# A change to a kernel

A Trainium2 kernel in Tile for eight cores. Each change is traced through the code before it is run; then its result is given, and at the end why.

## The inputs

From the reference program:

~~~python
kernel_name = 'mk_seq_preln_d1_jaxref_r8_4b14d4'
_drawn_inputs = setup_float32
def setup_float32(seed: int=0):
    np.random.seed(seed)
    _w = jnp.asarray
    def _L0_attn_setup():
        import jax, jax.numpy as jnp
        import numpy as np
        HEADS = 16
        def _fm(t):
            return jax.nn.elu(t) + 1.0
        key = jax.random.key(0)
        ks = jax.random.split(key, 9)
        B, N, D = (4, 1024, 128)
        s = 1.0 / np.sqrt(D)
        return {'x': jax.random.normal(ks[0], (B, N, D), dtype=jnp.float32), 'wq': jax.random.normal(ks[1], (D, D), dtype=jnp.float32) * s, 'bq': jnp.zeros((D,), dtype=jnp.float32), 'wk': jax.random.normal(ks[2], (D, D), dtype=jnp.float32) * s, 'bk': jnp.zeros((D,), dtype=jnp.float32), 'wv': jax.random.normal(ks[3], (D, D), dtype=jnp.float32) * s, 'bv': jnp.zeros((D,), dtype=jnp.float32), 'wo': jax.random.normal(ks[4], (D, D), dtype=jnp.float32) * s, 'bo': jnp.zeros((D,), dtype=jnp.float32)}
    _L0_attn_in = _L0_attn_setup()
    def _L0_ffn_setup():
        import jax, jax.numpy as jnp
        import numpy as np
        B, S, D, E, F = (2, 256, 128, 8, 512)
        key = jax.random.key(0)
        ks = jax.random.split(key, 4)
        return {'hidden_states': jax.random.normal(ks[0], (B, S, D), dtype=jnp.float32), 'Wr': jax.random.normal(ks[1], (D, E), dtype=jnp.float32) * (1.0 / np.sqrt(D)), 'W1': jax.random.normal(ks[2], (E, D, F), dtype=jnp.float32) * (1.0 / np.sqrt(D)), 'b1': jnp.zeros((E, F), dtype=jnp.float32), 'W2': jax.random.normal(ks[3], (E, F, D), dtype=jnp.float32) * (1.0 / np.sqrt(F)), 'b2': jnp.zeros((E, D), dtype=jnp.float32)}
    _L0_ffn_in = _L0_ffn_setup()
    _d = {'L0_attn_x': _L0_attn_in['x'], 'L0_attn_wq': _L0_attn_in['wq'], 'L0_attn_bq': _L0_attn_in['bq'], 'L0_attn_wk': _L0_attn_in['wk'], 'L0_attn_bk': _L0_attn_in['bk'], 'L0_attn_wv': _L0_attn_in['wv'], 'L0_attn_bv': _L0_attn_in['bv'], 'L0_attn_wo': _L0_attn_in['wo'], 'L0_attn_bo': _L0_attn_in['bo'], 'L0_ffn_Wr': _L0_ffn_in['Wr'], 'L0_ffn_W1': _L0_ffn_in['W1'], 'L0_ffn_b1': _L0_ffn_in['b1'], 'L0_ffn_W2': _L0_ffn_in['W2'], 'L0_ffn_b2': _L0_ffn_in['b2']}
    _x0 = _d['L0_attn_x']
    _d['L0_attn_x'] = jax.random.normal(jax.random.fold_in(jax.random.key(0), 1), (4, 512, 128), dtype=_x0.dtype)
    del _x0
    return _d
def setup_float32(seed=0):
    import zlib
    import numpy as np
    out = dict(_drawn_inputs(seed))
    spreads = {'L0_attn_bq': (0.0, 2.0),
     'L0_attn_bk': (0.0, 2.0),
     'L0_attn_bv': (0.0, 0.1),
     'L0_attn_bo': (0.0, 0.1),
     'L0_ffn_b1': (0.0, 0.314),
     'L0_ffn_b2': (0.0, 0.1)}
    factors = {}
    for name, (base, spread) in spreads.items():
        noise = np.random.default_rng([zlib.crc32(name.encode()), seed]).standard_normal(out[name].shape)
        drawn = base * np.exp(spread * noise) if base else spread * noise
        out[name] = jnp.asarray(drawn.astype(out[name].dtype))
    for name, factor in factors.items():
        out[name] = (out[name] * factor).astype(out[name].dtype)
    return out
def setup_inputs():
    return {k: jnp.asarray(v).astype(jnp.bfloat16) for k, v in setup_float32(0).items()}
~~~

## The kernel

This version passes the check below.

~~~python
from concourse import bass, libnrt, mybir
F32 = mybir.dt.float32
BF = mybir.dt.bfloat16
U32 = mybir.dt.uint32
I32 = mybir.dt.int32
ACT = mybir.ActivationFunctionType
ALU = mybir.AluOpType
AX = mybir.AxisListType
ENG = mybir.EngineType
CAP = 64
def input_shard_spec():
    return {"L0_attn_x": (("core_a", "core_b"), None, None)}
def kernel(tc, ins, outs):
    nc = tc.nc
    out = outs[0]
    W = {k.replace("L0_attn_", "").replace("L0_ffn_", ""): v[tuple(slice(None) for _ in v.shape)] for k, v in ins.items()}
    V, S, T, G, Y = nc.vector, nc.scalar, nc.tensor, nc.gpsimd, nc.sync
    with tc.sbuf_pool(name="sb", bufs=1) as sb, tc.psum_pool(name="ps", bufs=1) as ps:
        def st(shape, dt=BF, name=None):
            return sb.tile(shape, dt, name=name, tag=name)
        def bank(b, shape, name, dt=F32):
            return ps.tile(shape, dt, name=name, tag=f"b{b}")
        with tc.manual_schedule(engines={ENG.PE, ENG.Activation, ENG.DVE, ENG.Pool, ENG.SP}):
            body(tc, nc, W, V, S, T, G, Y, st, bank, out)
def body(tc, nc, W, V, S, T, G, Y, st, bank, out):
    xa = st([128, 4, 128], name="xa")
    wkvq = st([128, 384], name="wkvq")
    wr = st([128, 8], name="wr")
    wo = st([128, 128], name="wo")
    bo = st([128, 1], name="bo")
    w1 = st([128, 8, 512], name="w1")
    w2 = st([128, 8, 512], name="w2")
    bkq = st([128, 256], name="bkq")
    b1 = st([128, 512], name="b1")
    b2 = st([128, 128], name="b2")
    BO = st([128, 264], name="BO")
    row = st([128, 2, 8], name="row")
    vb1 = st([128, 256], name="vb1")
    Y.dma_start(out=xa[:], in_=W["x"][0].rearrange("(p j) d -> p j d", j=4))
    S.dma_start(out=wkvq[:, 0:128], in_=W["wk"])
    ones = st([128, 128], name="ones")
    eights = st([128, 128], name="eights")
    V.memset(ones[:], 1.0)
    V.memset(bkq[:], 0.0)
    V.memset(bkq[0:2, :], 1.0)
    ones4 = ones[:].unsqueeze(1).broadcast_to([128, 4, 128])
    Y.dma_start(out=bkq[0:1, 0:128], in_=W["bk"].unsqueeze(0))
    S.dma_start(out=wkvq[:, 128:256], in_=W["wv"])
    S.preload_act_table_set("natural_log_exp_and_others")
    Y.dma_start(out=wkvq[:, 256:384], in_=W["wq"])
    Y.dma_start(out=bkq[0:1, 128:256], in_=W["bq"].unsqueeze(0))
    Y.dma_start(out=wo[:], in_=W["wo"])
    Y.dma_start(out=wr[:], in_=W["Wr"])
    Y.dma_start(out=w1[:], in_=W["W1"].rearrange("e d f -> d e f"))
    Y.dma_start(out=w2[:], in_=W["W2"].rearrange("e (p c) d -> p e (c d)", c=4))
    epsc = st([128, 1], F32, name="epsc")
    epsz = st([128, 1], F32, name="epsz")
    neg1 = st([128, 1], F32, name="neg1")
    V.memset(epsc[:], 1e-5)
    V.memset(neg1[:], -1.0)
    V.memset(epsz[:], 1e-6)
    CW = st([128, 272], name="CW")
    C, ident = CW[:, 0:128], CW[:, 128:256]
    G.affine_select(ident, ones[:], [[-1, 128]], ALU.is_equal, 0.0, base=0, channel_multiplier=1)
    G.dma_start(out=vb1[:, 0:128], in_=W["bv"].unsqueeze(0).broadcast_to([128, 128]))
    G.dma_start(out=bo[:], in_=W["bo"].unsqueeze(1))
    hpl = G.partition_id() % 2
    G.memset(vb1[:, 128:256], 1.0)
    bm = st([128, 128], name="bm")
    bmt = st([128, 128], name="bmt")
    G.affine_select(bmt[:].rearrange("p (a b) -> p a b", b=8), ones[:].rearrange("p (a b) -> p a b", b=8),
                    [[-8, 16], [0, 8]], ALU.is_ge, 0.0, base=0, channel_multiplier=1)
    G.affine_select(bm[:].rearrange("p (a b) -> p a b", b=8), bmt[:].rearrange("p (a b) -> p a b", b=8),
                    [[8, 16], [0, 8]], ALU.is_ge, 0.0, base=7, channel_multiplier=-1)
    every = [st([128, 8, 128], name=f"every{t}") for t in range(2)]
    V.tensor_scalar(C, ident, 1.0 / 128, None, ALU.subtract)
    V.memset(eights[:], 8.0)
    for t in range(2):
        V.memset(every[t][:], 0.0)
    def spin(b, n, k=4):
        warm = bank(b, [128, 512], f"warm{nc.next_id()}")
        for _ in range(n):
            T.matmul(warm[:, 0:128 * k], ones[:], ones4[:, 0:k, :], start=True, stop=True)
    pT = [bank((1, 5)[g], [128, 2, 128], f"pT{g}", BF) for g in range(2)]
    pcwk = bank(0, [128, 128], "pcwk")
    pbk = bank(2, [128, 128], "pbk")
    pcwv = bank(6, [128, 256], "pcwv")
    wc = st([128, 384], name="wc")
    bk1 = st([128, 128], F32, name="bk1")
    stt = st([128, 4, 6], F32, name="stt")
    mv = st([128, 4, 2], F32, name="mv")
    lnv = st([128, 4], F32, name="lnv")
    rs = st([128, 4], F32, name="rs")
    rso = st([128, 2], name="rso")
    xT = st([128, 4, 128], name="xT")
    xoT = st([128, 2, 128], name="xoT")
    u1 = st([128, 4, 128], F32, name="u1")
    ek = st([128, 4, 128], name="ek")
    kf = st([128, 4, 128], name="kf")
    vs = st([128, 4, 128], name="vs")
    spin(7, 4, 4)
    spin(7, 1, 3)
    for j in range(2):
        T.transpose(pT[0][:, j, :], xa[:, j, :], ident)
    T.matmul(pcwk[:], C, wkvq[:, 0:128], start=True, stop=True)
    for j in range(2):
        T.transpose(pT[1][:, j, :], xa[:, 2 + j, :], ident)
    T.matmul(pbk[:], ones[:], bkq[:, 0:128], start=True, stop=True)
    spin(7, 1, 1)
    for j in range(2):
        V.bn_stats(stt[:, j, :], xa[:, j, :])
    for j in range(2):
        V.bn_aggr(mv[:, j, :], stt[:, j, :])
    V.tensor_copy(xT[:, 0:2, :], pT[0][:])
    S.copy(wc[:, 0:128], pcwk[:])
    S.activation(lnv[:, 0:2], mv[:, 0:2, 1], ACT.Ln, bias=epsc[:], scale=1.0)
    S.copy(bk1[:], pbk[:])
    S.activation(rs[:, 0:2], lnv[:, 0:2], ACT.Exp, scale=-0.5)
    S.copy(xT[:, 2:4, :], pT[1][:])
    for j in range(2, 4):
        V.bn_stats(stt[:, j, :], xa[:, j, :])
    for j in range(2, 4):
        V.bn_aggr(mv[:, j, :], stt[:, j, :])
    S.activation(lnv[:, 2:4], mv[:, 2:4, 1], ACT.Ln, bias=epsc[:], scale=1.0)
    S.activation(rs[:, 2:4], lnv[:, 2:4], ACT.Exp, scale=-0.5)
    pkk = [bank((3, 4)[g], [128, 2, 128], f"pkk{g}") for g in range(2)]
    pv = [bank((0, 2)[g], [128, 2, 128], f"pv{g}") for g in range(2)]
    pwT = bank(1, [128, 128], "pwT", BF)
    woT = st([128, 128], name="woT")
    for i in range(2):
        T.matmul(pkk[0][:, i, :], xT[:, i, :], wc[:, 0:128], start=True, stop=True)
    T.matmul(pcwv[:], C, wkvq[:, 128:384], start=True, stop=True)
    for i in range(2):
        T.matmul(pkk[1][:, i, :], xT[:, 2 + i, :], wc[:, 0:128], start=True, stop=True)
    T.transpose(pwT[:], wo[:], ident)
    G.tensor_copy(xoT[:], xT[:, bass.ds(hpl, 2, step=2), :])
    G.tensor_copy(rso[:], rs[:, bass.ds(hpl, 2, step=2)])
    def k_in(j):
        V.scalar_tensor_tensor(u1[:, j, :], pkk[j // 2][:, j % 2, :], rs[:, j:j + 1], bk1[:], ALU.mult, ALU.add)
    def k_exp(g):
        S.activation(ek[:, 2 * g:2 * g + 2, :], u1[:, 2 * g:2 * g + 2, :], ACT.Exp, bias=neg1[:], scale=1.0)
    def k_out(E, g):
        sl = slice(2 * g, 2 * g + 2)
        E.scalar_tensor_tensor(kf[:, sl, :], ek[:, sl, :], 1.0, u1[:, sl, :], ALU.min, ALU.max)
    k_in(0)
    k_in(1)
    V.tensor_copy(wc[:, 256:384], pcwv[:, 128:256])
    S.copy(wc[:, 128:256], pcwv[:, 0:128])
    k_exp(0)
    for j in range(4):
        T.matmul(pv[j // 2][:, j % 2, :], xT[:, j, :], wc[:, 128:256], start=True, stop=True)
    k_in(2)
    k_in(3)
    prs = bank(1, [128, 2, 128], "prs")
    V.tensor_copy(woT[:], pwT[:])
    for t in range(2):
        T.matmul(prs[:, t, :], rso[:, t:t + 1].broadcast_to([128, 128]), ident, start=True, stop=True)
    xnT = st([128, 2, 128], name="xnT")
    V.tensor_tensor(xnT[:], xoT[:], prs[:], ALU.mult)
    S.activation(vs[:, 0, :], pv[0][:, 0, :], ACT.Copy, scale=rs[:, 0:1])
    k_exp(1)
    V.tensor_scalar(vs[:, 1, :], pv[0][:, 1, :], rs[:, 1:2], None, ALU.mult)
    k_out(V, 0)
    S.activation(vs[:, 2, :], pv[1][:, 0, :], ACT.Copy, scale=rs[:, 2:3])
    S.activation(vs[:, 3, :], pv[1][:, 1, :], ACT.Copy, scale=rs[:, 3:4])
    pset = bank(6, [128, 8], "pset")
    T.matmul(pset[:], C, wr[:], start=True, stop=True)
    pq = bank(5, [128, 2, 128], "pq")
    T.matmul(pq[:], bkq[:, 128:256], ones4[:, 0:2, :], start=True, stop=False)
    T.matmul(pq[:], wc[:, 256:384], xnT[:], start=False, stop=True)
    V.tensor_copy(CW[:, 256:264], pset[:])
    k_out(V, 1)
    V.tensor_tensor(CW[:, 264:272], pset[:], CW[:, 256:264], ALU.subtract)
    eq_ = st([128, 2, 128], name="eq_")
    qT = st([128, 2, 128], name="qT")
    S.activation(eq_[:], pq[:], ACT.Exp, bias=neg1[:], scale=1.0)
    WO = st([128, 264], name="WO")
    G.memset(BO[:], 0.0)
    G.tensor_copy(WO[:, 128:256], wo[:])
    pk = bank(3, [128, 2, 128], "pk")
    for g in range(2):
        for j in (2 * g, 2 * g + 1):
            T.matmul(pk[:], kf[:, j, :], vb1[:], start=(j == 0), stop=False, skip_group_check=True)
            T.matmul(pk[:, 0, :], kf[:, j, :], vs[:, j, :], start=False, stop=(j == 3), skip_group_check=True)
    pset2 = bank(6, [128, 512], "pset2")
    T.matmul(pset2[0:1, 136:400], bo[:], CW[:, 0:264], start=True, stop=True)
    T.matmul(pset2[:, 0:128], woT[:], CW[:, 0:128], start=True, stop=True)
    T.matmul(pset2[:, 128:136], woT[:], CW[:, 256:264], start=True, stop=False)
    T.matmul(pset2[:, 128:136], woT[:], CW[:, 264:272], start=False, stop=True)
    V.scalar_tensor_tensor(qT[:], eq_[:], 1.0, pq[:], ALU.min, ALU.max)
    BD = st([128, 2, 128], name="BD")
    V.tensor_tensor(BD[:], pk[:], bm[:].unsqueeze(1).broadcast_to([128, 2, 128]), ALU.mult)
    S.copy(BO[0:1, :], pset2[0:1, 136:400])
    S.copy(WO[:, 0:128], pset2[:, 0:128])
    S.copy(WO[:, 256:264], pset2[:, 128:136])
    G.memset(b1[:], 0.0)
    G.dma_start(out=b1[0:8, :], in_=W["b1"])
    G.memset(b2[:], 0.0)
    G.dma_start(out=b2[0:8, :], in_=W["b2"])
    io8 = st([128, 2, 8], U32, name="io8")
    G.iota(io8[:], [[0, 2], [1, 8]], base=0, channel_multiplier=0)
    up = st([128, 128], name="up")
    G.affine_select(up[:], eights[:], [[1, 128]], ALU.is_gt, 0.0, base=0, channel_multiplier=-1)
    G.memset(row[:], 0.0)
    G.iota(row[0:1], [[0, 2], [1, 8]], base=-256, channel_multiplier=0, allow_small_or_imprecise_dtypes=True)
    ohs = st([128, 8, CAP], name="ohs")
    G.affine_select(ohs[:], ones[:, 0:CAP].unsqueeze(1).broadcast_to([128, 8, CAP]), [[1, 8], [0, CAP]], ALU.is_equal, 0.0,
                    base=0, channel_multiplier=-1)
    iosl = st([128, 8, CAP], name="iosl")
    G.iota(iosl[:], [[1, 8], [8, CAP]], base=-256, channel_multiplier=0, allow_small_or_imprecise_dtypes=True)
    iocol = st([128, 4], F32, name="iocol")
    G.iota(iocol[0:CAP, :], [[2, 4]], base=-256, channel_multiplier=8, allow_small_or_imprecise_dtypes=True)
    G.iota(iocol[CAP:128, :], [[2, 4]], base=-255, channel_multiplier=8, allow_small_or_imprecise_dtypes=True)
    p2 = bank(0, [128, 2, 256], "p2")
    pl = bank(6, [128, 2, 8], "pl")
    for t in range(2):
        T.matmul(p2[:, t, :], xoT[:, t, :], CW[:, 0:256], start=(t == 0), stop=False, skip_group_check=True)
    lz = st([128, 2, 128], F32, name="lz")
    zz = st([128, 2, 128], F32, name="zz")
    sc = st([128, 2, 128], name="sc")
    pdn = [bank((5, 1)[t], [128, 2, 128], f"pdn{t}") for t in range(2)]
    for t in range(2):
        T.matmul(pdn[t][:, 1, :], BD[:, 1, :], qT[:, t, :], start=True, stop=True)
        T.matmul(pdn[t][:, 0, :], BD[:, 0, :], qT[:, t, :], start=True, stop=True)
    for t in range(2):
        T.matmul(pl[:, t, :], xoT[:, t, :], CW[:, 256:264], start=(t == 0), stop=False, skip_group_check=True)
        T.matmul(pl[:, t, :], xoT[:, t, :], CW[:, 264:272], start=False, stop=False, skip_group_check=True)
    for t in range(2):
        T.matmul(p2[:, t, :], ones[:], BO[:, 0:256], start=False, stop=False, skip_group_check=True)
        T.matmul(pl[:, t, :], ones[:], BO[:, 256:264], start=False, stop=False, skip_group_check=True)
    spin(4, 1, 4)
    pcm = bank(7, [128, 24], "pcm")
    T.matmul(pcm[:, 0:16], ones[:], row[:].rearrange("p a b -> p (a b)"), start=True, stop=False, skip_group_check=True)
    for t in range(2):
        S.activation(lz[:, t, :], pdn[t][:, 1, :], ACT.Ln, bias=epsz[:], scale=1.0)
    for t in range(2):
        S.activation(zz[:, t, :], lz[:, t, :], ACT.Exp, scale=-1.0)
        V.tensor_tensor(sc[:, t, :], pdn[t][:, 0, :], zz[:, t, :], ALU.mult)
    for t in range(2):
        T.matmul(pl[:, t, :], sc[:, t, :], WO[:, 256:264], start=False, stop=True, skip_group_check=True)
        T.matmul(p2[:, t, :], sc[:, t, :], WO[:, 0:256], start=False, stop=True, skip_group_check=True)
    sq = st([128, 2, 128], name="sq")
    ssq = st([128, 2], F32, name="ssq")
    ln2 = st([128, 2], F32, name="ln2")
    rn2 = st([128, 2], F32, name="rn2")
    hr = st([128, 2], F32, name="hr")
    l8 = st([128, 2, 8], F32, name="l8")
    ix = st([128, 2, 8], U32, name="ix")
    eqn = st([128, 2, 8], name="eqn")
    dl = st([128, 2, 8], F32, name="dl")
    vj = st([128, 2, 8], F32, name="vj")
    v = st([128, 2], F32, name="v")
    vb = st([128, 2], name="vb")
    xn2 = st([128, 2, 128], name="xn2")
    x2s = st([128, 2, 128], F32, name="x2s")
    P = st([128, 2, 8, CAP], name="P")
    PT = st([128, 4, 2, 128], name="PT")
    spin(4, 3, 4)
    for t in range(2):
        S.activation(sq[:, t, :], p2[:, t, 0:128], ACT.Square, accum_out=ssq[:, t:t + 1])
    for t in range(2):
        V.max(l8[:, t, :], pl[:, t, :])
    for t in range(2):
        V.max_index(ix[:, t, :], l8[:, t, :], pl[:, t, :])
    V.tensor_tensor(eqn[:], io8[:], ix[:, :, 0:1].broadcast_to([128, 2, 8]), ALU.is_equal)
    T.matmul(pcm[:, 0:8], up[:], eqn[:, 0, :], start=False, stop=True, skip_group_check=True)
    T.matmul(pcm[:, 8:16], up[:], eqn[:, 1, :], start=False, stop=False, skip_group_check=True)
    T.matmul(pcm[:, 8:16], eights[:], eqn[:, 0, :], start=False, stop=True, skip_group_check=True)
    T.matmul(pcm[:, 16:24], eights[:], eqn[:, 0, :], start=False, stop=False, skip_group_check=True)
    T.matmul(pcm[:, 16:24], eights[:], eqn[:, 1, :], start=False, stop=True, skip_group_check=True)
    S.activation(ln2[:], ssq[:], ACT.Ln, bias=epsc[:], scale=1.0 / 128)
    S.activation(rn2[:], ln2[:], ACT.Exp, scale=-0.5)
    for t in range(2):
        S.activation(xn2[:, t, :], p2[:, t, 0:128], ACT.Copy, scale=rn2[:, t:t + 1])
    S.preload_act_table_set("gelu_and_others")
    for t in range(2):
        V.scalar_tensor_tensor(vj[:, t, :], pcm[:, 8 * t:8 * t + 8], 1.0, eqn[:, t, :], ALU.mult, ALU.mult, accum_out=v[:, t:t + 1])
    for t in range(2):
        V.tensor_scalar(P[:, t], iosl[:], v[:, t:t + 1], None, ALU.is_equal)
    G.tensor_copy(vb[:], v[:])
    pre = [bank(b, [128, 2, 4, CAP], f"pre{b}") for b in (4, 2, 3)]
    def hidden_bias(i, dst):
        for k in range(2):
            c = 2 * (i % 2) + k
            T.matmul(dst[:, k], b1[:, c::4], ohs[:, 4 * (i // 2):4 * (i // 2) + 4, :], start=(k == 0), stop=False, skip_group_check=True)
    def hidden(i, dst, src):
        for k in range(2):
            c = 2 * (i % 2) + k
            for j in range(4):
                e = 4 * (i // 2) + j
                T.matmul(dst[:, k, j, :], w1[:, e, c::4], src[:, e, :], start=False, stop=True, skip_group_check=True)
    def slot_bias(dst, firsts):
        for g in range(4):
            T.matmul(dst[g], ohs[:, 2 * g:2 * g + 2, :].rearrange("p a b -> p (a b)"), b2[:],
                     start=(g in firsts), stop=False, skip_group_check=True)
    def project(q, dst, src, c):
        for j in range(4):
            e = 4 * q + j
            T.matmul(dst[e // 2][CAP * (e % 2):CAP * (e % 2) + CAP, :], src[:, c, j, :], w2[:, e, 128 * c:128 * c + 128],
                     start=False, stop=(c == 3), skip_group_check=True)
    for i in range(3):
        hidden_bias(i, pre[i])
    pg = [bank((5, 1)[q], [128, 4, CAP], f"pg{q}") for q in range(2)]
    xe = st([128, 8, CAP], name="xe")
    for t in range(2):
        for q in range(2):
            T.matmul(pg[q][:], xn2[:, t, :], P[:, t, 4 * q:4 * q + 4, :], start=(t == 0), stop=(t == 1))
    pvr = bank(7, [128, 2, 128], "pvr")
    cm = st([128, 1], F32, name="cm")
    flag = st([1, 1], I32, name="flag")
    V.tensor_reduce(cm[:], pcm[:, 16:24], AX.X, ALU.max)
    V.tensor_scalar(hr[:], rn2[:], 0.5, None, ALU.mult)
    V.tensor_copy(flag[:], cm[0:1, :])
    for t in range(2):
        V.tensor_scalar(dl[:, t, :], pl[:, t, :], l8[:, t, 0:1], hr[:, t:t + 1], ALU.subtract, ALU.mult)
    for q in range(2):
        V.tensor_copy(xe[:, 4 * q:4 * q + 4, :], pg[q][:])
    pre.append(bank(6, [128, 2, 4, CAP], "pre6"))
    hidden_bias(3, pre[3])
    for t in range(2):
        T.matmul(pvr[:, t, :], vb[:, t:t + 1].broadcast_to([128, 128]), ident, start=True, stop=True)
    th = st([128, 2, 8], F32, name="th")
    S.activation(th[:], dl[:], ACT.Tanh)
    fv = nc.values_load(flag[0:1, 0:1], min_val=0, max_val=8 * 256)
    h = [st([128, 4, 4, CAP], name=f"h{q}") for q in range(2)]
    osb = st([128, 4, 128], name="osb")
    poA = bank(5, [128, 2, 128], "poA")
    poB = [bank((1, 4)[g], [128, 128], f"poB{g}") for g in range(2)]
    po = [poA[:, 0, :], poA[:, 1, :], poB[0][:], poB[1][:]]
    for i in range(4):
        hidden(i, pre[i], xe)
        if i < 3:
            S.activation(h[i // 2][:, 2 * (i % 2):2 * (i % 2) + 2], pre[i][:], ACT.Gelu)
    for k in range(2):
        S.activation(h[1][:, 2 + k], pre[3][:, k], ACT.Gelu)
    slot_bias(po, (0, 2, 3))
    for c in range(4):
        project(0, po, h[0], c)
    es = st([128, 2], F32, name="es")
    ta = st([128, 2, 8], F32, name="ta")
    tb = st([128, 2, 8], F32, name="tb")
    pmx = st([128, 2], F32, name="pmx")
    vr = st([128, 2, 128], name="vr")
    def match(g, dst, codes):
        V.tensor_scalar(dst[:, g], codes[:], iocol[:, g:g + 1], None, ALU.is_equal)
    V.tensor_copy(vr[:], pvr[:])
    V.tensor_scalar(ta[:], th[:], -1.0, 1.0, ALU.mult, ALU.add)
    match(0, PT, vr)
    V.reciprocal(ta[:], ta[:])
    match(1, PT, vr)
    V.scalar_tensor_tensor(tb[:], th[:], 1.0, ta[:], ALU.add, ALU.mult)
    match(2, PT, vr)
    V.tensor_reduce(es[:], tb[:], AX.X, ALU.add)
    match(3, PT, vr)
    V.reciprocal(pmx[:], es[:])
    V.tensor_copy(x2s[:], p2[:, :, 128:256])
    V.tensor_copy(osb[:, 0:2, :], poA[:])
    y = st([128, 2, 128], name="y")
    yp = [bank((0, 7)[t], [128, 128], f"yp{t}") for t in range(2)]
    def combine(q, dst, tokens, slots):
        for t in range(2):
            for g in (2 * q, 2 * q + 1):
                T.matmul(dst[t][:], tokens[:, g, t, :], slots[:, g, :], start=(g == 0), stop=(g == 3))
    for c in range(4):
        project(1, po, h[1], c)
    combine(0, yp, PT, osb)
    S.copy(osb[:, 3, :], po[3])
    vq = st([128, 2], F32, name="vq")
    vlo = st([128, 2], F32, name="vlo")
    vqb = st([128, 2], name="vqb")
    def more():
        V.tensor_scalar(vq[:], vq[:], -8.0 * CAP, None, ALU.add)
        V.tensor_scalar(vlo[:], vq[:], -256.0, -2048.0, ALU.is_lt, ALU.mult)
        V.tensor_tensor(vqb[:], vq[:], vlo[:], ALU.add)
        for t in range(2):
            V.tensor_scalar(P[:, t], iosl[:], vq[:, t:t + 1], None, ALU.is_equal)
        xe2 = st([128, 8, CAP], name="xe2")
        pg2 = bank(2, [128, 8, CAP], "pg2")
        for t in range(2):
            T.matmul(pg2[:], xn2[:, t, :], P[:, t], start=(t == 0), stop=(t == 1))
        V.tensor_copy(xe2[:], pg2[:])
        h2 = [st([128, 4, 4, CAP], name=f"h2{q}") for q in range(2)]
        for i in range(4):
            pr = bank((3, 6)[i % 2], [128, 2, 4, CAP], f"pr{i}")
            hidden_bias(i, pr)
            hidden(i, pr, xe2)
            S.activation(h2[i // 2][:, 2 * (i % 2):2 * (i % 2) + 2], pr[:], ACT.Gelu)
        PT2 = st([128, 4, 2, 128], name="PT2")
        vr2 = st([128, 2, 128], name="vr2")
        pv2 = bank(2, [128, 2, 128], "pv2")
        for t in range(2):
            T.matmul(pv2[:, t, :], vqb[:, t:t + 1].broadcast_to([128, 128]), ident, start=True, stop=True)
        V.tensor_copy(vr2[:], pv2[:])
        for g in range(4):
            match(g, PT2, vr2)
        po2 = bank(3, [128, 4, 128], "po2")
        pos = [po2[:, g, :] for g in range(4)]
        slot_bias(pos, (0,))
        for q in range(2):
            for c in range(4):
                project(q, pos, h2[q], c)
        osb2 = st([128, 4, 128], name="osb2")
        V.tensor_copy(osb2[:], po2[:])
        yp2 = [bank((2, 6)[t], [128, 128], f"yp2{t}") for t in range(2)]
        for q in range(2):
            combine(q, yp2, PT2, osb2)
        for t in range(2):
            V.scalar_tensor_tensor(x2s[:, t, :], yp2[t][:], pmx[:, t:t + 1], x2s[:, t, :], ALU.mult, ALU.add)
    with tc.If(fv > 8 * CAP):
        V.tensor_copy(vq[:], v[:])
        with tc.For_i(1, (fv + (8 * CAP - 1)) // (8 * CAP), 1):
            more()
    V.tensor_copy(osb[:, 2, :], po[2])
    combine(1, yp, PT, osb)
    for t in range(2):
        V.scalar_tensor_tensor(y[:, t, :], yp[t][:], pmx[:, t:t + 1], x2s[:, t, :], ALU.mult, ALU.add)
    with tc.collective(replica_groups=[list(range(8))], shared_outs=[every[0][:], every[1][:]], sems=2) as cc:
        for arm in tc.SwitchCoreId([ENG.Pool]):
            r = arm.logical % 8
            root = libnrt.PhysicalAddress.from_phys(
                libnrt.logical_to_physical_core_id(arm.logical - r, arm.node_id_4), node_id=arm.node_id_4)
            mask = libnrt.get_dma_mask_from_physical(arm.pa.phys, root.phys)
            for t in range(2):
                cc.remote_dma(every[t][:, r, :], y[:, t, :], remote_sem=cc.sems[t], pid=root.pnc,
                              routing_id=root.rid, dma_engine_mask=mask)
            if r == 0:
                for t in range(2):
                    cc.wait_inc(cc.sems[t], 96, acquire=[every[t][:]])
    for t in range(2):
        Y.dma_start(out=out.rearrange("b (p t h) d -> t p b (h d)", h=2, t=2)[t],
                    in_=every[t][:].rearrange("p (b h) d -> p b (h d)", h=2))
~~~

## The check

Each version is built for the chip and then run in the instruction-level simulator with its race detector on. The run must end, and the outputs must be finite and agree with the reference within bounds. A version can fail by a data race, a semaphore race, a deadlock, NaN or inf, wrong values, a read of memory that it has not written, or a refusal by the build. The simulator fills memory that was never written with NaN and refuses most reads of bytes that still belong to an earlier tile. Tile gives a tile its slot at its first write; tiles of one tag take their slots in the order in which the code first writes them, while other ready work may be reordered; a deadlock over slots is found when the kernel is built.

## Change 1, to the kernel above

~~~diff
--- before.py
+++ after.py
@@ -43,14 +43,18 @@
     V.memset(ones[:], 1.0)
     V.memset(bkq[:], 0.0)
     V.memset(bkq[0:2, :], 1.0)
+    V.memset(b1[:], 0.0)
+    V.memset(b2[:], 0.0)
     ones4 = ones[:].unsqueeze(1).broadcast_to([128, 4, 128])
     Y.dma_start(out=bkq[0:1, 0:128], in_=W["bk"].unsqueeze(0))
-    S.dma_start(out=wkvq[:, 128:256], in_=W["wv"])
+    S.dma_start(out=wkvq[:, 256:384], in_=W["wq"])
     S.preload_act_table_set("natural_log_exp_and_others")
-    Y.dma_start(out=wkvq[:, 256:384], in_=W["wq"])
     Y.dma_start(out=bkq[0:1, 128:256], in_=W["bq"].unsqueeze(0))
     Y.dma_start(out=wo[:], in_=W["wo"])
     Y.dma_start(out=wr[:], in_=W["Wr"])
+    Y.dma_start(out=wkvq[:, 128:256], in_=W["wv"])
+    Y.dma_start(out=b1[0:8, :], in_=W["b1"])
+    Y.dma_start(out=b2[0:8, :], in_=W["b2"])
     Y.dma_start(out=w1[:], in_=W["W1"].rearrange("e d f -> d e f"))
     Y.dma_start(out=w2[:], in_=W["W2"].rearrange("e (p c) d -> p e (c d)", c=4))
     epsc = st([128, 1], F32, name="epsc")
@@ -72,11 +76,10 @@
                     [[-8, 16], [0, 8]], ALU.is_ge, 0.0, base=0, channel_multiplier=1)
     G.affine_select(bm[:].rearrange("p (a b) -> p a b", b=8), bmt[:].rearrange("p (a b) -> p a b", b=8),
                     [[8, 16], [0, 8]], ALU.is_ge, 0.0, base=7, channel_multiplier=-1)
+    G.memset(BO[:], 0.0)
     every = [st([128, 8, 128], name=f"every{t}") for t in range(2)]
     V.tensor_scalar(C, ident, 1.0 / 128, None, ALU.subtract)
     V.memset(eights[:], 8.0)
-    for t in range(2):
-        V.memset(every[t][:], 0.0)
     def spin(b, n, k=4):
         warm = bank(b, [128, 512], f"warm{nc.next_id()}")
         for _ in range(n):
@@ -93,30 +96,29 @@
     rs = st([128, 4], F32, name="rs")
     rso = st([128, 2], name="rso")
     xT = st([128, 4, 128], name="xT")
+    xs = st([128, 4, 128], name="xs")
     xoT = st([128, 2, 128], name="xoT")
     u1 = st([128, 4, 128], F32, name="u1")
     ek = st([128, 4, 128], name="ek")
     kf = st([128, 4, 128], name="kf")
-    vs = st([128, 4, 128], name="vs")
-    spin(7, 4, 4)
-    spin(7, 1, 3)
+    spin(7, 5, 4)
     for j in range(2):
         T.transpose(pT[0][:, j, :], xa[:, j, :], ident)
     T.matmul(pcwk[:], C, wkvq[:, 0:128], start=True, stop=True)
     for j in range(2):
         T.transpose(pT[1][:, j, :], xa[:, 2 + j, :], ident)
     T.matmul(pbk[:], ones[:], bkq[:, 0:128], start=True, stop=True)
-    spin(7, 1, 1)
+    spin(7, 1, 2)
     for j in range(2):
         V.bn_stats(stt[:, j, :], xa[:, j, :])
     for j in range(2):
         V.bn_aggr(mv[:, j, :], stt[:, j, :])
-    V.tensor_copy(xT[:, 0:2, :], pT[0][:])
+    for g in range(2):
+        V.tensor_copy(xT[:, 2 * g:2 * g + 2, :], pT[g][:])
     S.copy(wc[:, 0:128], pcwk[:])
     S.activation(lnv[:, 0:2], mv[:, 0:2, 1], ACT.Ln, bias=epsc[:], scale=1.0)
     S.copy(bk1[:], pbk[:])
     S.activation(rs[:, 0:2], lnv[:, 0:2], ACT.Exp, scale=-0.5)
-    S.copy(xT[:, 2:4, :], pT[1][:])
     for j in range(2, 4):
         V.bn_stats(stt[:, j, :], xa[:, j, :])
     for j in range(2, 4):
@@ -124,17 +126,16 @@
     S.activation(lnv[:, 2:4], mv[:, 2:4, 1], ACT.Ln, bias=epsc[:], scale=1.0)
     S.activation(rs[:, 2:4], lnv[:, 2:4], ACT.Exp, scale=-0.5)
     pkk = [bank((3, 4)[g], [128, 2, 128], f"pkk{g}") for g in range(2)]
-    pv = [bank((0, 2)[g], [128, 2, 128], f"pv{g}") for g in range(2)]
-    pwT = bank(1, [128, 128], "pwT", BF)
-    woT = st([128, 128], name="woT")
     for i in range(2):
         T.matmul(pkk[0][:, i, :], xT[:, i, :], wc[:, 0:128], start=True, stop=True)
-    T.matmul(pcwv[:], C, wkvq[:, 128:384], start=True, stop=True)
     for i in range(2):
         T.matmul(pkk[1][:, i, :], xT[:, 2 + i, :], wc[:, 0:128], start=True, stop=True)
-    T.transpose(pwT[:], wo[:], ident)
+    T.matmul(pcwv[:, 128:256], C, wkvq[:, 256:384], start=True, stop=True)
+    spin(7, 1, 4)
     G.tensor_copy(xoT[:], xT[:, bass.ds(hpl, 2, step=2), :])
     G.tensor_copy(rso[:], rs[:, bass.ds(hpl, 2, step=2)])
+    for j in range(4):
+        G.tensor_scalar(xs[:, j, :], xa[:, j, :], rs[:, j:j + 1], None, ALU.mult)
     def k_in(j):
         V.scalar_tensor_tensor(u1[:, j, :], pkk[j // 2][:, j % 2, :], rs[:, j:j + 1], bk1[:], ALU.mult, ALU.add)
     def k_exp(g):
@@ -142,67 +143,98 @@
     def k_out(E, g):
         sl = slice(2 * g, 2 * g + 2)
         E.scalar_tensor_tensor(kf[:, sl, :], ek[:, sl, :], 1.0, u1[:, sl, :], ALU.min, ALU.max)
-    k_in(0)
-    k_in(1)
-    V.tensor_copy(wc[:, 256:384], pcwv[:, 128:256])
-    S.copy(wc[:, 128:256], pcwv[:, 0:128])
+    for j in range(4):
+        k_in(j)
+    S.copy(wc[:, 256:384], pcwv[:, 128:256])
     k_exp(0)
-    for j in range(4):
-        T.matmul(pv[j // 2][:, j % 2, :], xT[:, j, :], wc[:, 128:256], start=True, stop=True)
-    k_in(2)
-    k_in(3)
+    k_exp(1)
     prs = bank(1, [128, 2, 128], "prs")
-    V.tensor_copy(woT[:], pwT[:])
-    for t in range(2):
-        T.matmul(prs[:, t, :], rso[:, t:t + 1].broadcast_to([128, 128]), ident, start=True, stop=True)
+    pwT = bank(0, [128, 128], "pwT", BF)
+    woT = st([128, 128], name="woT")
+    pset = bank(2, [128, 8], "pset")
     xnT = st([128, 2, 128], name="xnT")
-    V.tensor_tensor(xnT[:], xoT[:], prs[:], ALU.mult)
-    S.activation(vs[:, 0, :], pv[0][:, 0, :], ACT.Copy, scale=rs[:, 0:1])
-    k_exp(1)
-    V.tensor_scalar(vs[:, 1, :], pv[0][:, 1, :], rs[:, 1:2], None, ALU.mult)
-    k_out(V, 0)
-    S.activation(vs[:, 2, :], pv[1][:, 0, :], ACT.Copy, scale=rs[:, 2:3])
-    S.activation(vs[:, 3, :], pv[1][:, 1, :], ACT.Copy, scale=rs[:, 3:4])
-    pset = bank(6, [128, 8], "pset")
-    T.matmul(pset[:], C, wr[:], start=True, stop=True)
     pq = bank(5, [128, 2, 128], "pq")
-    T.matmul(pq[:], bkq[:, 128:256], ones4[:, 0:2, :], start=True, stop=False)
-    T.matmul(pq[:], wc[:, 256:384], xnT[:], start=False, stop=True)
-    V.tensor_copy(CW[:, 256:264], pset[:])
-    k_out(V, 1)
-    V.tensor_tensor(CW[:, 264:272], pset[:], CW[:, 256:264], ALU.subtract)
     eq_ = st([128, 2, 128], name="eq_")
     qT = st([128, 2, 128], name="qT")
+    WO = st([128, 264], name="WO")
+    for t in range(2):
+        T.matmul(prs[:, t, :], rso[:, t:t + 1].broadcast_to([128, 128]), ident, start=True, stop=True)
+    T.matmul(pq[:], bkq[:, 128:256], ones4[:, 0:2, :], start=True, stop=False)
+    T.matmul(pset[:], C, wr[:], start=True, stop=True)
+    T.transpose(pwT[:], wo[:], ident)
+    V.tensor_tensor(xnT[:], xoT[:], prs[:], ALU.mult)
+    T.matmul(pcwv[:, 0:128], C, wkvq[:, 128:256], start=True, stop=True)
+    T.matmul(pq[:], wc[:, 256:384], xnT[:], start=False, stop=True)
+    k_out(V, 0)
+    S.copy(woT[:], pwT[:])
+    S.copy(wc[:, 128:256], pcwv[:, 0:128])
     S.activation(eq_[:], pq[:], ACT.Exp, bias=neg1[:], scale=1.0)
-    WO = st([128, 264], name="WO")
-    G.memset(BO[:], 0.0)
-    G.tensor_copy(WO[:, 128:256], wo[:])
-    pk = bank(3, [128, 2, 128], "pk")
-    for g in range(2):
-        for j in (2 * g, 2 * g + 1):
-            T.matmul(pk[:], kf[:, j, :], vb1[:], start=(j == 0), stop=False, skip_group_check=True)
-            T.matmul(pk[:, 0, :], kf[:, j, :], vs[:, j, :], start=False, stop=(j == 3), skip_group_check=True)
-    pset2 = bank(6, [128, 512], "pset2")
+    k_out(V, 1)
+    V.tensor_copy(CW[:, 256:264], pset[:])
+    V.tensor_tensor(CW[:, 264:272], pset[:], CW[:, 256:264], ALU.subtract)
+    V.scalar_tensor_tensor(qT[:], eq_[:], 1.0, pq[:], ALU.min, ALU.max)
+    pM = bank(7, [128, 128], "pM")
+    pk0 = bank(4, [128, 128], "pk0")
+    pk1 = bank(3, [128, 128], "pk1")
+    MT = st([128, 128], name="MT")
+    BD = st([128, 2, 128], name="BD")
+    for j in range(4):
+        T.matmul(pM[:], xs[:, j, :], kf[:, j, :], start=(j == 0), stop=(j == 3))
+        if j == 1:
+            for i in range(2):
+                T.matmul(pk1[:], kf[:, i, :], vb1[:, 128:256], start=(i == 0), stop=False)
+    for i in range(2, 4):
+        T.matmul(pk1[:], kf[:, i, :], vb1[:, 128:256], start=False, stop=(i == 3))
+    for i in range(4):
+        T.matmul(pk0[:], kf[:, i, :], vb1[:, 0:128], start=(i == 0), stop=False)
+    S.copy(MT[:], pM[:])
+    V.tensor_tensor(BD[:, 1, :], pk1[:], bm[:], ALU.mult)
+    T.matmul(pk0[:], MT[:], wc[:, 128:256], start=False, stop=True)
+    V.tensor_tensor(BD[:, 0, :], pk0[:], bm[:], ALU.mult)
+    p2 = bank(0, [128, 2, 256], "p2")
+    pl = bank(6, [128, 2, 8], "pl")
+    lz = st([128, 2, 128], F32, name="lz")
+    zz = st([128, 2, 128], F32, name="zz")
+    sc = st([128, 2, 128], name="sc")
+    pset2 = bank(2, [128, 512], "pset2")
     T.matmul(pset2[0:1, 136:400], bo[:], CW[:, 0:264], start=True, stop=True)
     T.matmul(pset2[:, 0:128], woT[:], CW[:, 0:128], start=True, stop=True)
     T.matmul(pset2[:, 128:136], woT[:], CW[:, 256:264], start=True, stop=False)
     T.matmul(pset2[:, 128:136], woT[:], CW[:, 264:272], start=False, stop=True)
-    V.scalar_tensor_tensor(qT[:], eq_[:], 1.0, pq[:], ALU.min, ALU.max)
-    BD = st([128, 2, 128], name="BD")
-    V.tensor_tensor(BD[:], pk[:], bm[:].unsqueeze(1).broadcast_to([128, 2, 128]), ALU.mult)
+    pden = bank(5, [128, 2, 128], "pden")
+    pnum = bank(1, [128, 2, 128], "pnum")
+    for t in range(2):
+        T.matmul(pden[:, t, :], BD[:, 1, :], qT[:, t, :], start=True, stop=True)
+    for t in range(2):
+        T.matmul(p2[:, t, :], xoT[:, t, :], CW[:, 0:256], start=(t == 0), stop=False, skip_group_check=True)
+    for t in range(2):
+        T.matmul(pnum[:, t, :], BD[:, 0, :], qT[:, t, :], start=True, stop=True)
     S.copy(BO[0:1, :], pset2[0:1, 136:400])
     S.copy(WO[:, 0:128], pset2[:, 0:128])
     S.copy(WO[:, 256:264], pset2[:, 128:136])
-    G.memset(b1[:], 0.0)
-    G.dma_start(out=b1[0:8, :], in_=W["b1"])
-    G.memset(b2[:], 0.0)
-    G.dma_start(out=b2[0:8, :], in_=W["b2"])
+    for t in range(2):
+        S.activation(lz[:, t, :], pden[:, t, :], ACT.Ln, bias=epsz[:], scale=1.0)
+        S.activation(zz[:, t, :], lz[:, t, :], ACT.Exp, scale=-1.0)
+    for t in range(2):
+        T.matmul(pl[:, t, :], xoT[:, t, :], CW[:, 256:264], start=(t == 0), stop=False, skip_group_check=True)
+        T.matmul(pl[:, t, :], xoT[:, t, :], CW[:, 264:272], start=False, stop=False, skip_group_check=True)
+    for t in range(2):
+        T.matmul(p2[:, t, :], ones[:], BO[:, 0:256], start=False, stop=False, skip_group_check=True)
+        T.matmul(pl[:, t, :], ones[:], BO[:, 256:264], start=False, stop=False, skip_group_check=True)
+    pcm = bank(7, [128, 24], "pcm")
+    T.matmul(pcm[:, 0:16], ones[:], row[:].rearrange("p a b -> p (a b)"), start=True, stop=False, skip_group_check=True)
+    for t in range(2):
+        V.tensor_tensor(sc[:, t, :], pnum[:, t, :], zz[:, t, :], ALU.mult)
+    for t in range(2):
+        T.matmul(pl[:, t, :], sc[:, t, :], WO[:, 256:264], start=False, stop=True, skip_group_check=True)
+        T.matmul(p2[:, t, :], sc[:, t, :], WO[:, 0:256], start=False, stop=True, skip_group_check=True)
+    G.tensor_copy(WO[:, 128:256], wo[:])
+    G.memset(row[:], 0.0)
+    G.iota(row[0:1], [[0, 2], [1, 8]], base=-256, channel_multiplier=0, allow_small_or_imprecise_dtypes=True)
     io8 = st([128, 2, 8], U32, name="io8")
     G.iota(io8[:], [[0, 2], [1, 8]], base=0, channel_multiplier=0)
     up = st([128, 128], name="up")
     G.affine_select(up[:], eights[:], [[1, 128]], ALU.is_gt, 0.0, base=0, channel_multiplier=-1)
-    G.memset(row[:], 0.0)
-    G.iota(row[0:1], [[0, 2], [1, 8]], base=-256, channel_multiplier=0, allow_small_or_imprecise_dtypes=True)
     ohs = st([128, 8, CAP], name="ohs")
     G.affine_select(ohs[:], ones[:, 0:CAP].unsqueeze(1).broadcast_to([128, 8, CAP]), [[1, 8], [0, CAP]], ALU.is_equal, 0.0,
                     base=0, channel_multiplier=-1)
@@ -211,34 +243,6 @@
     iocol = st([128, 4], F32, name="iocol")
     G.iota(iocol[0:CAP, :], [[2, 4]], base=-256, channel_multiplier=8, allow_small_or_imprecise_dtypes=True)
     G.iota(iocol[CAP:128, :], [[2, 4]], base=-255, channel_multiplier=8, allow_small_or_imprecise_dtypes=True)
-    p2 = bank(0, [128, 2, 256], "p2")
-    pl = bank(6, [128, 2, 8], "pl")
-    for t in range(2):
-        T.matmul(p2[:, t, :], xoT[:, t, :], CW[:, 0:256], start=(t == 0), stop=False, skip_group_check=True)
-    lz = st([128, 2, 128], F32, name="lz")
-    zz = st([128, 2, 128], F32, name="zz")
-    sc = st([128, 2, 128], name="sc")
-    pdn = [bank((5, 1)[t], [128, 2, 128], f"pdn{t}") for t in range(2)]
-    for t in range(2):
-        T.matmul(pdn[t][:, 1, :], BD[:, 1, :], qT[:, t, :], start=True, stop=True)
-        T.matmul(pdn[t][:, 0, :], BD[:, 0, :], qT[:, t, :], start=True, stop=True)
-    for t in range(2):
-        T.matmul(pl[:, t, :], xoT[:, t, :], CW[:, 256:264], start=(t == 0), stop=False, skip_group_check=True)
-        T.matmul(pl[:, t, :], xoT[:, t, :], CW[:, 264:272], start=False, stop=False, skip_group_check=True)
-    for t in range(2):
-        T.matmul(p2[:, t, :], ones[:], BO[:, 0:256], start=False, stop=False, skip_group_check=True)
-        T.matmul(pl[:, t, :], ones[:], BO[:, 256:264], start=False, stop=False, skip_group_check=True)
-    spin(4, 1, 4)
-    pcm = bank(7, [128, 24], "pcm")
-    T.matmul(pcm[:, 0:16], ones[:], row[:].rearrange("p a b -> p (a b)"), start=True, stop=False, skip_group_check=True)
-    for t in range(2):
-        S.activation(lz[:, t, :], pdn[t][:, 1, :], ACT.Ln, bias=epsz[:], scale=1.0)
-    for t in range(2):
-        S.activation(zz[:, t, :], lz[:, t, :], ACT.Exp, scale=-1.0)
-        V.tensor_tensor(sc[:, t, :], pdn[t][:, 0, :], zz[:, t, :], ALU.mult)
-    for t in range(2):
-        T.matmul(pl[:, t, :], sc[:, t, :], WO[:, 256:264], start=False, stop=True, skip_group_check=True)
-        T.matmul(p2[:, t, :], sc[:, t, :], WO[:, 0:256], start=False, stop=True, skip_group_check=True)
     sq = st([128, 2, 128], name="sq")
     ssq = st([128, 2], F32, name="ssq")
     ln2 = st([128, 2], F32, name="ln2")
@@ -251,11 +255,11 @@
     vj = st([128, 2, 8], F32, name="vj")
     v = st([128, 2], F32, name="v")
     vb = st([128, 2], name="vb")
-    xn2 = st([128, 2, 128], name="xn2")
+    x2c = st([128, 2, 128], name="x2c")
     x2s = st([128, 2, 128], F32, name="x2s")
     P = st([128, 2, 8, CAP], name="P")
     PT = st([128, 4, 2, 128], name="PT")
-    spin(4, 3, 4)
+    spin(4, 2, 4)
     for t in range(2):
         S.activation(sq[:, t, :], p2[:, t, 0:128], ACT.Square, accum_out=ssq[:, t:t + 1])
     for t in range(2):
@@ -268,15 +272,14 @@
     T.matmul(pcm[:, 8:16], eights[:], eqn[:, 0, :], start=False, stop=True, skip_group_check=True)
     T.matmul(pcm[:, 16:24], eights[:], eqn[:, 0, :], start=False, stop=False, skip_group_check=True)
     T.matmul(pcm[:, 16:24], eights[:], eqn[:, 1, :], start=False, stop=True, skip_group_check=True)
+    S.copy(x2c[:], p2[:, :, 0:128])
     S.activation(ln2[:], ssq[:], ACT.Ln, bias=epsc[:], scale=1.0 / 128)
     S.activation(rn2[:], ln2[:], ACT.Exp, scale=-0.5)
-    for t in range(2):
-        S.activation(xn2[:, t, :], p2[:, t, 0:128], ACT.Copy, scale=rn2[:, t:t + 1])
     S.preload_act_table_set("gelu_and_others")
     for t in range(2):
         V.scalar_tensor_tensor(vj[:, t, :], pcm[:, 8 * t:8 * t + 8], 1.0, eqn[:, t, :], ALU.mult, ALU.mult, accum_out=v[:, t:t + 1])
     for t in range(2):
-        V.tensor_scalar(P[:, t], iosl[:], v[:, t:t + 1], None, ALU.is_equal)
+        V.tensor_scalar(P[:, t], iosl[:], v[:, t:t + 1], rn2[:, t:t + 1], ALU.is_equal, ALU.mult)
     G.tensor_copy(vb[:], v[:])
     pre = [bank(b, [128, 2, 4, CAP], f"pre{b}") for b in (4, 2, 3)]
     def hidden_bias(i, dst):
@@ -304,30 +307,42 @@
     xe = st([128, 8, CAP], name="xe")
     for t in range(2):
         for q in range(2):
-            T.matmul(pg[q][:], xn2[:, t, :], P[:, t, 4 * q:4 * q + 4, :], start=(t == 0), stop=(t == 1))
+            T.matmul(pg[q][:], x2c[:, t, :], P[:, t, 4 * q:4 * q + 4, :], start=(t == 0), stop=(t == 1))
     pvr = bank(7, [128, 2, 128], "pvr")
     cm = st([128, 1], F32, name="cm")
     flag = st([1, 1], I32, name="flag")
+    ALLE = (ENG.PE, ENG.Activation, ENG.DVE, ENG.Pool, ENG.SP)
+    regs = nc.alloc_registers("passes", engines=ALLE)
+    reg = {r.engine: r for r in regs}
+    def load_flag(e):
+        nc.reg_load(reg[e], flag[0:1, 0:1])
     V.tensor_reduce(cm[:], pcm[:, 16:24], AX.X, ALU.max)
     V.tensor_scalar(hr[:], rn2[:], 0.5, None, ALU.mult)
     V.tensor_copy(flag[:], cm[0:1, :])
-    for t in range(2):
+    def gate_arg(t):
         V.tensor_scalar(dl[:, t, :], pl[:, t, :], l8[:, t, 0:1], hr[:, t:t + 1], ALU.subtract, ALU.mult)
-    for q in range(2):
-        V.tensor_copy(xe[:, 4 * q:4 * q + 4, :], pg[q][:])
+    gate_arg(0)
+    V.tensor_copy(xe[:, 0:4, :], pg[0][:])
+    S.copy(xe[:, 4:8, :], pg[1][:])
+    gate_arg(1)
+    load_flag(ENG.DVE)
+    load_flag(ENG.Pool)
+    load_flag(ENG.SP)
     pre.append(bank(6, [128, 2, 4, CAP], "pre6"))
-    hidden_bias(3, pre[3])
     for t in range(2):
         T.matmul(pvr[:, t, :], vb[:, t:t + 1].broadcast_to([128, 128]), ident, start=True, stop=True)
     th = st([128, 2, 8], F32, name="th")
     S.activation(th[:], dl[:], ACT.Tanh)
-    fv = nc.values_load(flag[0:1, 0:1], min_val=0, max_val=8 * 256)
+    for t in range(2):
+        G.memset(every[t][:], 0.0)
     h = [st([128, 4, 4, CAP], name=f"h{q}") for q in range(2)]
     osb = st([128, 4, 128], name="osb")
     poA = bank(5, [128, 2, 128], "poA")
     poB = [bank((1, 4)[g], [128, 128], f"poB{g}") for g in range(2)]
     po = [poA[:, 0, :], poA[:, 1, :], poB[0][:], poB[1][:]]
     for i in range(4):
+        if i == 3:
+            hidden_bias(3, pre[3])
         hidden(i, pre[i], xe)
         if i < 3:
             S.activation(h[i // 2][:, 2 * (i % 2):2 * (i % 2) + 2], pre[i][:], ACT.Gelu)
@@ -365,6 +380,11 @@
         project(1, po, h[1], c)
     combine(0, yp, PT, osb)
     S.copy(osb[:, 3, :], po[3])
+    V.tensor_copy(osb[:, 2, :], po[2])
+    combine(1, yp, PT, osb)
+    load_flag(ENG.PE)
+    load_flag(ENG.Activation)
+    fv = nc.snap(regs, min_val=0, max_val=8 * 256)
     vq = st([128, 2], F32, name="vq")
     vlo = st([128, 2], F32, name="vlo")
     vqb = st([128, 2], name="vqb")
@@ -373,11 +393,11 @@
         V.tensor_scalar(vlo[:], vq[:], -256.0, -2048.0, ALU.is_lt, ALU.mult)
         V.tensor_tensor(vqb[:], vq[:], vlo[:], ALU.add)
         for t in range(2):
-            V.tensor_scalar(P[:, t], iosl[:], vq[:, t:t + 1], None, ALU.is_equal)
+            V.tensor_scalar(P[:, t], iosl[:], vq[:, t:t + 1], rn2[:, t:t + 1], ALU.is_equal, ALU.mult)
         xe2 = st([128, 8, CAP], name="xe2")
         pg2 = bank(2, [128, 8, CAP], "pg2")
         for t in range(2):
-            T.matmul(pg2[:], xn2[:, t, :], P[:, t], start=(t == 0), stop=(t == 1))
+            T.matmul(pg2[:], x2c[:, t, :], P[:, t], start=(t == 0), stop=(t == 1))
         V.tensor_copy(xe2[:], pg2[:])
         h2 = [st([128, 4, 4, CAP], name=f"h2{q}") for q in range(2)]
         for i in range(4):
@@ -410,8 +430,6 @@
         V.tensor_copy(vq[:], v[:])
         with tc.For_i(1, (fv + (8 * CAP - 1)) // (8 * CAP), 1):
             more()
-    V.tensor_copy(osb[:, 2, :], po[2])
-    combine(1, yp, PT, osb)
     for t in range(2):
         V.scalar_tensor_tensor(y[:, t, :], yp[t][:], pmx[:, t:t + 1], x2s[:, t, :], ALU.mult, ALU.add)
     with tc.collective(replica_groups=[list(range(8))], shared_outs=[every[0][:], every[1][:]], sems=2) as cc:
~~~

### Trace

**1. Hunks, in order.**
- Head: `b1`/`b2` memsets move to V and their loads to Y; `wq` goes to the S queue, `wv` to Y. The `BO` memset moves earlier on G; the `every` memsets leave V.
- `xs` is new, `vs` is dropped, and the spins on bank 7 change. Both `xT` copies go to V.
- `pv` is dropped, `pcwv` (bank 6) is written in two halves, and G fills `xs`.
- Middle: `pwT` moves to bank 0, `pset` and `pset2` to bank 2. `pM` (7), `pk0` (4), `pk1` (3), `pden` (5) and `pnum` (1) replace `pk` and `pdn`. The `p2`, `pl` and `pcm` matmuls move up. The G writes of `WO[:, 128:256]` and `row` now stand below them.
- Routing: `x2c` replaces `xn2`, and `rn2` is folded into `P`.
- Tail: registers are loaded per engine, `every` is zeroed on G, and bank 2's `osb` copy and `combine(1, ...)` move above the `If`.

**2. Head loads.** `V.memset(b1[:], 0.0)` precedes `Y.dma_start(out=b1[0:8, :], ...)` in the code, and likewise for `b2`, so each load is a later write of the same tile and is ordered after it. `wkvq` is loaded in three disjoint column ranges: 0:128, 256:384 and 128:256. Each precedes its matmul. Closed.

**3. The half writes of `pcwv`.** The first is `T.matmul(pcwv[:, 128:256], C, wkvq[:, 256:384], start=True, stop=True)`; later comes the 0:128 half with `start=True`. Does the second start destroy the first half? The Trainium skill's PSUM page states that the starting matmul clears the written bits of the bank and quadrants and not the data. The first half is complete and nothing accumulates onto it again. `S.copy(wc[:, 256:384], pcwv[:, 128:256])` reads intact numbers.

**4. The value path.** `pM` sums over j = 0..3 `xs[:, j]`ᵀ `kf[:, j]`, giving [d, k]. For j = 0 it starts; after j = 1 two `pk1` matmuls follow on bank 3; j = 3 stops. The interleaved groups lie in banks 7 and 3, so neither start clears the other. `pk0` starts with i = 0 (kf times the `bv` columns of `vb1`) and closes with `T.matmul(pk0[:], MT[:], wc[:, 128:256], start=False, stop=True)`, giving kfᵀ(xs·C·wv) + kfᵀbv. That equals the former sum algebraically. `xs` is written by `G.tensor_scalar` from SBUF operands only, so Pool touches no PSUM.

**5. Bank sequence.** Bank 0: `pcwk`, `pwT`, `p2`. Bank 1: `pT0`, `prs`, `pnum`, `pg1`. Bank 2: `pbk`, `pset`, `pset2`, `pre2`. Bank 5: `pT1`, `pq`, `pden`, `pg0`. The last reader of `pq`, `V.scalar_tensor_tensor(qT[:], ...)`, stands above the first write of `pden`. The last reader of `pset`, the `CW[:, 264:272]` subtraction, stands above `pset2`. Bank 7: `pM` is read by `S.copy(MT[:], pM[:])` before `pcm`'s first write. No old tile is needed after its successor's first write.

**6. Moved read: `row`.** Who writes `row` before `T.matmul(pcm[:, 0:16], ones[:], row[:].rearrange("p a b -> p (a b)"), start=True, ...)`? Above it the only mention is `row = st([128, 2, 8], name="row")`, which writes nothing. `G.memset(row[:], 0.0)` and `G.iota(row[0:1], ...)` now come after the last `p2` matmul. In the old code both stood above the `pcm` matmul. Dependencies follow the accesses as the code traces them, so the matmul has no earlier writer to wait on; the memset becomes a write after a read. All 128 partitions of `row` are contracted, so every one is read unwritten, and as the tile gets its slot at its first write it does not even hold one at this read.

**7. Moved read: `WO`.** `T.matmul(p2[:, t, :], sc[:, t, :], WO[:, 0:256], start=False, stop=True, ...)` for t = 0 and 1 reads columns 0:256. Earlier writers are `S.copy(WO[:, 0:128], ...)` and `S.copy(WO[:, 256:264], ...)`. Columns 128:256 are written only by `G.tensor_copy(WO[:, 128:256], wo[:])`, one line below the loop. Could Pool happen to run first? The later write is ordered behind both matmuls as a write after a read, so it cannot. Those 128 columns hold never-written bytes at both reads.

**8. Other G operands.** `BO` is zeroed at the head, before the copy into `BO[0:1, :]`. `up`, `io8`, `ohs`, `iosl` and `iocol` are all written before their first readers further down. Only `row` and the middle of `WO` were overtaken.

**9. `P` and `x2c`.** `rn2` is written by S before `V.tensor_scalar(P[:, t], iosl[:], v[:, t:t + 1], rn2[:, t:t + 1], ALU.is_equal, ALU.mult)`; both pointer scalars are F32, which the rule of one shared dtype asks for. The scaled one-hot times unscaled `x2c` gives the normalised token. `more()` uses the same form.

**10. Tail.** `flag` is written by V before any `load_flag`. All five registers are loaded before `nc.snap`. The `every` memsets on G stand before the collective, as the former ones on V did. `osb[:, 2, :]` and `osb[:, 3, :]` are both written before `combine(1, yp, PT, osb)`. What `snap` accepts for a register set is not in the printed lines; nothing here shows a fault.

**11. Weighing.** Steps 6 and 7 hold on every schedule, since the writers trail the readers in traced order. The `row` read is first in code, the `WO` read follows. Both would surface as NaN in `pcm` and `p2` if they were let through, but the direct event is a read of bytes that nothing has written. A hang is unlikely, because the matmuls have no wait on the late Pool writes. The forecast is a failure by reading unwritten memory, first at `row`.

Verdict before the run: it reads memory that it has not written, or goes out of bounds (chance of passing: 4 in 100).

### Result

The version read memory that it had not written, or went out of bounds.

~~~text
concourse.bass_interp.WorkerFailure: Worker process crashed during simulation: 1 (exit code 1), 2 (exit code 1), 3 (exit code 1), 4 (exit code 1), 5 (exit code 1), 6 (exit code 1), 7 (exit code 1), 8 (exit code 1)
Worker 1 raised RuntimeError: Attempt to read data for sbuf tensor row_113 (id: 17) accessed memory that's uninitialized
(The other workers' errors are in this exception's `raised`, and on stderr.)
~~~

## Trying a fix

Step 6 found this fault: row_113, uninitialized in Worker 1, is the tile `row` read by the `pcm` matmul. Step 7 found the same slip for columns 128:256 of `WO`. The repair moves the three Pool writes above both reads, where `WO` is declared.

~~~diff
--- before.py
+++ after.py
@@ -158,4 +158,7 @@
     qT = st([128, 2, 128], name="qT")
     WO = st([128, 264], name="WO")
+    G.memset(row[:], 0.0)
+    G.iota(row[0:1], [[0, 2], [1, 8]], base=-256, channel_multiplier=0, allow_small_or_imprecise_dtypes=True)
+    G.tensor_copy(WO[:, 128:256], wo[:])
     for t in range(2):
         T.matmul(prs[:, t, :], rso[:, t:t + 1].broadcast_to([128, 128]), ident, start=True, stop=True)
@@ -229,7 +232,4 @@
         T.matmul(pl[:, t, :], sc[:, t, :], WO[:, 256:264], start=False, stop=True, skip_group_check=True)
         T.matmul(p2[:, t, :], sc[:, t, :], WO[:, 0:256], start=False, stop=True, skip_group_check=True)
-    G.tensor_copy(WO[:, 128:256], wo[:])
-    G.memset(row[:], 0.0)
-    G.iota(row[0:1], [[0, 2], [1, 8]], base=-256, channel_multiplier=0, allow_small_or_imprecise_dtypes=True)
     io8 = st([128, 2, 8], U32, name="io8")
     G.iota(io8[:], [[0, 2], [1, 8]], base=0, channel_multiplier=0)
~~~

With the writes traced first, the `pcm` and `p2` matmuls wait for Pool. The three instructions need only `wo` and no later result, so Pool gains no circular wait, and no tile or bank is added. The remaining risk is a fault that the early stop hid: the register set given to `nc.snap`, the late zeroing of `every`, or rounding from `rn2` folded into `P`. None shows in the code, so a pass is likely. Chance of passing: 88 in 100.

The patched version passed the check.

The pass confirms that the moved writes close both reads, together with the rest of the change; the patched version was not run on a chip. The patch cures the fault. It adds no more order than the two reads need, and every part of the change but the place of the three Pool writes stays. No run tested the move of `WO`'s copy apart from the move of `row`'s writes, so that half rests on the code.

## Why change 1 failed

The rule that decides the case comes from the code and from Tile's tracing: a dependency is taken from the accesses in code order. A write traced later becomes a write after a read and gives that read no producer. Before the change all three `G` writes stood above the matmuls that read them, which gave each read its producer.

A chip's results would be wrong too (not run): by the code, all 128 partitions of `row` are contracted into the slot offsets in `pcm`, so leftover SBUF bytes would corrupt the routing, and `WO`'s would corrupt `p2`.

The trace in hindsight. The forecast before the first run was right, and step 6 decided it. Step 7 follows from the code; the failing run stopped at `row` and does not show it.

Step 5 is incomplete, and not false, in "Bank 5: `pT1`, `pq`, `pden`, `pg0`": `poA` follows on bank 5. Its other lists likewise stop early: `yp0` follows on bank 0, `poB0` on bank 1, and `pg2`, `pv2` and `yp20` on bank 2. Step 1 is false in "bank 2's `osb` copy": the copy reads `po[2]`, which is `poB[0]` on bank 1, and the 2 is an index and not a bank. The pass of the patched version settles the doubt in step 10 about `snap`, as far as build and simulator go.

To carry over. When reads are moved up or writes are moved down in Tile code, check for each operand tile, part by part, that every write which fills what a read needs (memset, iota, copy, DMA or any other) still stands above that read; a writer traced later gives the read nothing to wait for.
